# A change to a kernel

A Trainium2 kernel in raw Bass. Each change is traced through the code before it is run; then its result is given, and at the end why.

## The inputs

The reference program's inputs, by name, type and shape:

~~~text
x: float32 [32, 256, 128]
adj: float32 [32, 256, 256]
L0_gnn_e_weight: float32 [128, 128]
L0_gnn_Wx: float32 [128, 128]
L0_gnn_Wh: float32 [128, 128]
L0_gnn_b: float32 [128]
L0_ffn_Wq_pk: float32 [128, 1024]
L0_ffn_pk_keys: float32 [2, 128, 8, 64]
L0_ffn_Wq: float32 [128, 1024]
L0_ffn_keys_table: float32 [131072, 128]
L0_ffn_values_table: float32 [131072, 128]
L0_ffn_Wo: float32 [1024, 128]
~~~

## The kernel

This version passes the check below. Parts that the changes do not touch are left out, as marked.

~~~python
# ... lines 1 to 6 stand in the diff
NK = 128
NKV = NK * NK
TOP = 16
C = L // 128
EPS_LN, EPS_NORM = 1e-5, 1e-7
LOWEST = -3.0e38
REPLACED = -3.4e38
PAIRS = [(0, 1, 16), (1, 1, 8), (2, 1, 5), (3, 1, 4), (4, 1, 3), (5, 3, 2), (8, 8, 1)]
NC = sum(ni * nj for _, ni, nj in PAIRS)
assert NC == sum(TOP // (i + 1) for i in range(TOP))
SLOTS = 4
# ... lines 18 to 24 stand in the diff
    def up(self):
        self.value += 1
        return self.value
def build(nc, x, adj, we, wx, wh, bias, wqpk, pkeys, wq, kv, wo, out):
# ... lines 29 to 31 left out
    X = mybir.AxisListType.X
    ctx = ExitStack()
    with ctx:
        def sb(name, shape, dt=fp32):
            return ctx.enter_context(nc.sbuf_tensor(name, shape, dt))
        def sem(name):
            return ctx.enter_context(nc.semaphore(name))
        we_sb, wx_sb, wh_sb = (sb(n, [128, D]) for n in ("we_sb", "wx_sb", "wh_sb"))
        bias_sb = sb("bias_sb", [128, 1])
        wqpk_sb = sb("wqpk_sb", [128, 8, 128])
        keys_bd = sb("keys_bd", [128, 2, 4, 2, NK])
        wq_sb = sb("wq_sb", [128, H, D])
        wo_sb = sb("wo_sb", [128, H, D])
        ident = sb("ident", [128, 128])
        identb = sb("identb", [128, 128], bf16)
        maskb = sb("maskb", [128, 128], bf16)
        iota_i = sb("iota_i", [128, H * TOP], i32)
        iota_c = sb("iota_c", [128, NC])
        rowbase = sb("rowbase", [128, H, TOP])
# ... lines 51 to 62 stand in the diff
        v_flat = V[:, :, :, :].rearrange("p h c d -> p (h c) d")
        lnT_g = v_flat[:, 0:8, :].rearrange("p (g r) d -> p g r d", g=2)
# ... lines 65 to 71 stand in the diff
        x1 = sb("x1", [128, C, D])
        stats = sb("stats", [128, 6])
        mv = sb("mv", [128, 2])
        std = sb("std", [128, 1])
        rs = sb("rs", [128, 1])
        ln = sb("ln", [128, D])
# ... lines 78 to 90 left out
        h_ring = hot[:, :, :, :].rearrange("p a k n -> p (a k n)")[:, 0:2 * STEPS * B] \
            .rearrange("p (s b) -> p s b", b=B)
        rowf = sb("rowf", [128, H, TOP])
        idx = sb("idx", [128, C, H * TOP], u32)
        wexp = sb("wexp", [128, H, TOP])
        wsum = sb("wsum", [128, H])
        w = sb("w", [128, C, H, TOP])
        nmax = sb("nmax", [128, 2])
        rsum = sb("rsum", [128, 2])
        rrec = sb("rrec", [128, 2])
        P = sb("P", [128, 2, L])
        PT = sb("PT", [128, C, 128])
# ... lines 103 to 123 stand in the diff
        lnTg_ready = sem("lnTg_ready")
        beta_done = sem("beta_done")
        betag_ready = sem("betag_ready")
        agg_done = sem("agg_done")
        agg_ready = sem("agg_ready")
        h_ready = sem("h_ready")
        z_done = sem("z_done")
        h_copied = sem("h_copied")
        landed = [sem(f"landed{s}") for s in range(RING)]
        gate = sem("gate")
        ws_done = sem("ws_done")
        diag_ready = sem("diag_ready")
        idx_ready = sem("idx_ready")
# ... lines 137 to 150 left out
        mv_ready = sem("mv_ready")
        std_ready = sem("std_ready")
        ln_ready = sem("ln_ready")
        lnT_done = sem("lnT_done")
# ... lines 155 to 175 stand in the diff
                                     .rearrange("b (c p) m -> p (b c) m", p=128)).then_inc(adj_landed[g], 16)
            def store(n, c):
                sp.wait_ge(y_ready, n * 2 + (c + 2))
                sp.dma_start(out[bass.ds(n, 1), 128 * c:128 * c + 128, :].rearrange("b p d -> p (b d)"),
                             y[:, c, :]).then_inc(stored[c], 16)
            with sp.Fori(0, B) as n:
                for c in range(C):
                    store(n, c)
            for c in range(C):
                sp.wait_ge(stored[c], 16 * (B + 1))
        @block.gpsimd
        def _(pool):
            pool.memset(ident[:, :], 0.0).then_inc(consts, 1)
            pool.memset(identb[:, :], 0.0).then_inc(consts, 1)
            pool.memset(maskb[:, :], 0.0).then_inc(consts, 1)
            pool.memset(h_ring[:, 2 * STEPS - 1, :], 0.0).then_inc(consts, 1)
            pool.memset(eps[:, :], EPS_LN).then_inc(consts, 1)
            pool.iota(iota_i[:, :], pattern=[[NKV, H], [0, TOP]], base=0, channel_multiplier=0).then_inc(consts, 1)
            pool.wait_ge(consts, 3)
            for m in (ident, identb):
                pool.affine_select(out=m[:, :], in_=m[:, :], compare_op=ALU.not_equal, fill=1.0,
# ... lines 197 to 208 stand in the diff
                        pool.sem_inc(gate, 1)
                        for s in range(SLOTS):
                            col = h * TOP + k * SLOTS + s
                            pool.indirect_dma_start(
                                G[:, slot * SLOTS + s, :], None, kv,
                                bass.IndirectOffsetOnAxis(idx[:, c, col:col + 1], 0)).then_inc(landed[slot], 16)
            with pool.Fori(0, B) as n:
                for c in range(C):
                    gather(n, c)
# ... lines 218 to 240 stand in the diff
                    nc.scalar.activation(lnT_g[:, g].rearrange("p r d -> p (r d)"), bank[0][:, :],
                                         ACT.Copy).then_inc(lnTg_ready, 1)
                    act.wait_ge(norm_ready, i * 2 + (g + 1))
                    act.sem_inc(gate, 1)
                    act.wait_ge(beta_done, i * 2 + (g + 1))
# ... lines 246 to 264 stand in the diff
            def evac_attention(n, c, h):
                j = c * H + h
                act.wait_ge(pT_done, n * (C * H) + (j + 1))
                nc.scalar.activation(PT[:, 0:c + 1, :], pT_ps[:, 0:128 * (c + 1)].rearrange("p (a i) -> p a i", i=128),
                                     ACT.Copy).then_inc(pT_ready, 1)
                act.wait_ge(o_done, n * (C * H) + (j + 1))
                nc.scalar.activation(oT[:, :], o_ps[:, 0:128], ACT.Copy).then_inc(oT_ready, 1)
            def exponential(n, c, h):
                act.wait_ge(max_ready, n * (C * H) + (c * H + h + 1))
                nc.scalar.activation(P[:, h % 2, 0:128 * (c + 1)], score_ps[:, 0:128 * (c + 1)], ACT.Exp,
                                     bias=nmax[:, h % 2:h % 2 + 1],
                                     accum_out=rsum[:, h % 2:h % 2 + 1]).then_inc(exp_ready, 1)
# ... lines 277 to 284 stand in the diff
                    nc.scalar.activation(lnT[:, :], fill[1][:, 128:256], ACT.Copy).then_inc(lnT_ready, 1)
                    for f in range(2):
                        evac_fill(n, c, f, qpkT[:, 4 * f:4 * f + 4, :].rearrange("p a t -> p (a t)"))
                    for f in range(2):
                        evac_fill(n, c, 2 + f, qT[:, c, 4 * f:4 * f + 4, :].rearrange("p a t -> p (a t)"),
                                  float(D) ** -0.5)
# ... lines 291 to 361 stand in the diff
                pe.wait_ge(kv_ready, n * (2 * C * H) + (2 * j + 2))
                pe.sem_inc(gate, 1)
                for k in range(CHUNKS):
                    slot = (h % 2) * CHUNKS + k
# ... lines 366 to 374 stand in the diff
                pe.wait_ge(exp_ready, n * (C * H) + (j + 1))
                own = score_ps[:, 128 * c:128 * c + 128]
                nc.tensor.matmul(own, identb[:, :], maskb[:, :], start=True, stop=False)
                pe.wait_ge(kv_ready, n * (2 * C * H) + (2 * j + 4))
                last = nc.tensor.matmul(own, qT[:, c, h, :], KT[:, h, 128 * c:128 * c + 128], start=False, stop=True)
                if c:
                    last = nc.tensor.matmul(score_ps[:, 0:128], qT[:, c, h, :], KT[:, h, 0:128], start=True, stop=True)
                last.then_inc(scores_done, 1)
            def attention(n, c, h):
                j = c * H + h
                pe.wait_ge(p_ready, n * (C * H) + (j + 1))
                for a in range(c + 1):
                    last = nc.tensor.transpose(pT_ps[:, 128 * a:128 * a + 128], P[:, h % 2, 128 * a:128 * a + 128],
                                               ident[:, :])
                last.then_inc(pT_done, 1)
                pe.wait_ge(pT_ready, n * (C * H) + (j + 1))
                for a in range(c + 1):
                    last = nc.tensor.matmul(o_ps[:, 0:128], V[:, h, a, :], PT[:, a, :], start=(a == 0), stop=(a == c))
                last.then_inc(o_done, 1)
                if h == 0:
                    pe.wait_ge(y_ready, n * 2 + (c + 1))
                    pe.sem_inc(gate, 1)
                pe.wait_ge(oT_ready, n * (C * H) + (j + 1))
                last = nc.tensor.matmul(wo_ps[:, 0:128], oT[:, :], wo_sb[:, h, :], start=(h == 0), stop=(h == H - 1))
                if h == H - 1:
                    last.then_inc(wo_done, 1)
            def fill_bank(n, c, f, products):
                pe.wait_ge(fill_ready, n * (8 * C) + (8 * c + f + 1))
# ... lines 403 to 414 stand in the diff
                    for f in range(2):
                        fill_bank(n, c, f, [(slice(128 * a, 128 * a + 128), wqpk_sb[:, 4 * f + a, :], lnT[:, :])
                                            for a in range(4)])
                    for f in range(2):
                        fill_bank(n, c, 2 + f, [(slice(128 * a, 128 * a + 128), wq_sb[:, 4 * f + a, :], lnT[:, :])
                                                for a in range(4)])
                if step in (1, 2):
                    for hp in (2 * step - 2, 2 * step - 1):
# ... lines 423 to 443 stand in the diff
            chain = Count()
            def follow():
                dve.wait_ge(v_chain, chain.value)
            def clear_chain():
                follow()
# ... lines 449 to 514 stand in the diff
                dve.wait_ge(ws_done, n * (C * H * CHUNKS) + ((c * H + h - 1) * CHUNKS + RING))
                dve.sem_inc(gate, 1)
                nc.vector.tensor_tensor(diag[:, h % 2, :, :],
                                        ident_ps.unsqueeze(1).broadcast_to([128, TOP, 128]),
                                        w[:, c, h, :].unsqueeze(2).broadcast_to([128, TOP, 128]),
                                        ALU.mult).then_inc(diag_ready, 1)
# ... lines 521 to 524 left out
            def normalise(n, c, h):
                dve.wait_ge(exp_ready, n * (C * H) + (c * H + h + 2))
                nc.vector.reciprocal(rrec[:, h % 2:h % 2 + 1], rsum[:, h % 2:h % 2 + 1]).then_inc(v_chain, 1)
                chain.up()
                follow()
                nc.vector.tensor_scalar(P[:, h % 2, 0:128 * (c + 1)], P[:, h % 2, 0:128 * (c + 1)],
                                        rrec[:, h % 2:h % 2 + 1], None, ALU.mult).then_inc(p_ready, 1)
            def top16(jobs):
                marks = []
                for src, _, best, _ in jobs:
                    nc.vector.max(best[:, 0:8], src).then_inc(v_chain, 1)
                    marks.append(chain.up())
                for j, (src, rest, best, at) in enumerate(jobs):
                    dve.wait_ge(v_chain, marks[j])
                    nc.vector.match_replace(rest, best[:, 0:8], src, REPLACED).then_inc(v_chain, 1)
                    marks[j] = chain.up()
                    nc.vector.max_index(at[:, 0:8], best[:, 0:8], src).then_inc(v_chain, 1)
                    chain.up()
                for j, (_, rest, best, _) in enumerate(jobs):
                    dve.wait_ge(v_chain, marks[j])
                    nc.vector.max(best[:, 8:16], rest).then_inc(v_chain, 1)
                    marks[j] = chain.up()
                for j, (_, rest, best, at) in enumerate(jobs):
                    dve.wait_ge(v_chain, marks[j])
                    nc.vector.max_index(at[:, 8:16], best[:, 8:16], rest).then_inc(v_chain, 1)
                    chain.up()
            def layernorm(n, c):
# ... lines 552 to 554 left out
                dve.sem_inc(gate, 1)
                nc.vector.tensor_tensor(x1[:, c, :], x_all[:, bass.ds(n * 2 + c, 1), :].rearrange("p r d -> p (r d)"),
                                        fill[1][:, 0:128], ALU.add).then_inc(v_chain, 1)
                chain.up()
                follow()
                nc.vector.bn_stats(stats[:, :], x1[:, c, :]).then_inc(v_chain, 1)
# ... lines 561 to 564 left out
                nc.vector.reciprocal(rs[:, :], std[:, :]).then_inc(v_chain, 1)
                chain.up()
                follow()
                nc.vector.tensor_scalar(ln[:, :], x1[:, c, :], mv[:, 0:1], rs[:, :],
                                        ALU.subtract, ALU.mult).then_inc(ln_ready, 1)
            def half_keys(n, c, step):
                for hp in (2 * step - 2, 2 * step - 1):
                    dve.wait_ge(fill_ready, n * (8 * C) + (8 * c + 4 + hp + 3))
                    dve.sem_inc(gate, 1)
                    top16([(sims[:, hp, half, hh, :], spare[:, 2 * half + hh, :], S1[:, half, 2 * hp + hh, :],
                            I1[:, half, 2 * hp + hh, :]) for half in range(2) for hh in range(2)])
            def pairs(n, c):
                follow()
                nc.vector.tensor_tensor(I1f[:, 0], I1[:, 0], rowbase[:, :, :], ALU.add).then_inc(v_chain, 1)
                chain.up()
                nc.vector.tensor_scalar(I1f[:, 1], I1[:, 1], float(NK), None, ALU.mult).then_inc(v_chain, 1)
                chain.up()
                for dst, src in ((CV, S1), (CI, I1f)):
                    at = 0
                    if src is I1f:
                        follow()
                    for i0, ni, nj in PAIRS:
# ... lines 587 to 599 left out
                        nc.vector.tensor_tensor(o, a, b, ALU.add).then_inc(v_chain, 1)
                        chain.up()
                        at += ni * nj
                follow()
                for h0 in (0, 4):
                    top16([(CV[:, h, :], spare[:, h - h0, 0:NC], S2[:, h, :], P2[:, h, :])
                           for h in range(h0, h0 + 4)])
                follow()
                nc.vector.tensor_copy(P2f[:, :, :], P2[:, :, :]).then_inc(v_chain, 1)
# ... lines 609 to 615 stand in the diff
                nc.vector.tensor_tensor(
                    hot[:, :, :, :], P2f[:, hs, :].unsqueeze(3).broadcast_to(shape),
                    iota_c[:, :].unsqueeze(1).unsqueeze(1).broadcast_to(shape), ALU.is_equal).then_inc(v_chain, 1)
                chain.up()
                follow()
                nc.vector.tensor_tensor(hot[:, :, :, :], hot[:, :, :, :],
                                        CI[:, hs, :].unsqueeze(2).broadcast_to(shape), ALU.mult).then_inc(v_chain, 1)
                chain.up()
# ... lines 624 to 629 stand in the diff
                chain.up()
                follow()
                nc.vector.reciprocal(wsum[:, :], wsum[:, :]).then_inc(v_chain, 1)
                chain.up()
                follow()
                nc.vector.tensor_tensor(w[:, c, :, :], wexp[:, :, :],
# ... lines 636 to 642 stand in the diff
                if step in (1, 2):
# ... lines 644 to 686 stand in the diff
def kernel(**inputs):
    import numpy as _np
    import concourse.bacc as _bacc
    from concourse import mybir as _mybir
    from concourse.bass_utils import run_bass_kernel_spmd as _run
# ... lines 692 to 705 left out
~~~

## The check

Each version is built for the chip and then run in the instruction-level simulator with its race detector on. The run must end, and the outputs must be finite and agree with the reference within bounds. A version can fail by a data race, a semaphore race, a deadlock, NaN or inf, wrong values, a read of memory that it has not written, or a refusal by the build. The simulator fills memory that was never written with NaN and refuses most reads of bytes that still belong to an earlier tile.

## Change 1, to the kernel above

~~~diff
--- before.py
+++ after.py
@@ -1,6 +1,7 @@
 import concourse.bass as bass
 from concourse import mybir
 from contextlib import ExitStack
+import itertools
 B, L, D = 32, 256, 128
 H = 8
 DK = D // 2
@@ -18,7 +19,11 @@
 CHUNKS = TOP // SLOTS
 RING = 2 * CHUNKS
 STEPS = 16
+BLOCKS = L // STEPS
 assert STEPS * B == 512
+STEPS_START, STEPS_LN = 2, 2
+STEPS_BEFORE = 24
+STEPS_CHUNK = 6
 class Count:
     def __init__(self):
         self.value = 0
@@ -51,12 +56,8 @@
         eps = sb("eps", [128, 1])
         x_all = sb("x_all", [128, B * C, D])
         h_all = sb("h_all", [128, L, B])
-        xc_all = h_all[:, :, :].rearrange("p t b -> p (t b)").rearrange("p (r d) -> p r d", d=D)
-        rows = sb("rows", [128, (L + STEPS) * B])
-        G = rows[:, 0:RING * SLOTS * 2 * D].rearrange("p (s e) -> p s e", e=2 * D)
-        agg_all = rows[:, :].rearrange("p (t b) -> p t b", b=B)
+        G = sb("G", [128, RING * SLOTS, 2 * D])
         diag = sb("diag", [128, 2, TOP, 128])
-        sq = diag[:, :, :, :].rearrange("p a s n -> p a (s n)").rearrange("p a (r d) -> p a r d", d=D)
         KT = sb("KT", [128, H, L])
         V = sb("V", [128, H, C, D])
         adj_g = KT[:, :, :].rearrange("p (g r) m -> p g r m", g=2)
@@ -65,7 +66,8 @@
         beta_g = v_flat[:, 8:16, :].rearrange("p (g r) d -> p g r d", g=2)
         sims = sb("sims", [128, 4, 2, 2, NK])
         xn_g = sims[:, 0:2, :, :, :].rearrange("p g a b k -> p g (a b) k")
-        sums, mean, rstd = (sb(n, [128, B * C]) for n in ("sums", "mean", "rstd"))
+        x_stats = sb("x_stats", [128, B * C, 6])
+        mean, dmean, vsum, rstd = (sb(n, [128, B * C]) for n in ("mean", "dmean", "vsum", "rstd"))
         norm_g = sb("norm_g", [128, 2, 2 * C])
         rnorm_g = sb("rnorm_g", [128, 2, 2 * C])
         yT = sb("yT", [128, 128])
@@ -103,21 +105,22 @@
         oT = sb("oT", [128, 128])
         y = sb("y", [128, C, D])
         bank = [ctx.enter_context(nc.psum_tensor(f"bank{i}", [128, 512], fp32)) for i in range(8)]
-        kT_ps, v_ps, score_ps, pT_ps, wo_ps = bank[0:5]
+        kv_ps, score_ps, pT_ps, wo_ps = bank[0:4]
         o_ps = pT_ps[:, 256:512]
-        ident_ps = bank[5][:, 0:128]
+        ident_ps = bank[4][:, 0:128]
+        z_ps = bank[5:7]
         fill = bank[6:8]
         const_landed = sem("const_landed")
+        weights_landed = sem("weights_landed")
         x_landed = [sem(f"x_landed{q}") for q in range(4)]
         adj_landed = [sem(f"adj_landed{g}") for g in range(2)]
         consts = sem("consts")
+        bases_read = sem("bases_read")
         setup = sem("setup")
+        ident_copied = sem("ident_copied")
         v_chain = sem("v_chain")
-        centered = sem("centered")
-        squared = sem("squared")
         vars_ready = sem("vars_ready")
         std_all = sem("std_all")
-        adj_free = sem("adj_free")
         xn_ready = sem("xn_ready")
         norm_ready = sem("norm_ready")
         xnT_done = sem("xnT_done")
@@ -155,21 +158,21 @@
         lnT_ready = sem("lnT_ready")
         fill_done = sem("fill_done")
         fill_ready = sem("fill_ready")
-        pad_ready = sem("pad_ready")
         gaps = sem("gaps")
         gexp = sem("gexp")
-        N_CONST = 11
         NG = B // 2
         block = ctx.enter_context(nc.Block())
+        PLAN = [[0], [1], [2], [3], [4], [5], [], []]
+        FIRST_PLAN = [[], [], [], [], [0, 1], [2, 3], [4], [5]]
         @block.sync
         def _(sp):
             for q in range(4):
                 sp.dma_start(x_all[:, 16 * q:16 * q + 16, :],
                              x[8 * q:8 * q + 8].rearrange("b (c p) d -> p (b c) d", p=128)).then_inc(x_landed[q], 16)
-            sp.sem_inc(adj_free, 2)
+            sp.sem_inc(agg_done, 2)
             with sp.Fori(0, NG // 2) as i:
                 for g in range(2):
-                    sp.wait_ge(adj_free, i * 2 + (g + 1))
+                    sp.wait_ge(agg_done, i * 2 + (g + 1))
                     for k in range(2):
                         sp.dma_start(adj_g[:, g, 2 * k:2 * k + 2, :],
                                      adj[bass.ds(i * 4 + (2 * g + k), 1)]
@@ -197,12 +200,13 @@
                                    base=0, pattern=[[-1, 128]], channel_multiplier=1).then_inc(consts, 1)
             pool.affine_select(out=maskb[:, :], in_=maskb[:, :], compare_op=ALU.is_ge, fill=LOWEST,
                                base=0, pattern=[[-1, 128]], channel_multiplier=1).then_inc(consts, 1)
-            pool.wait_ge(setup, 1)
+            pool.wait_ge(bases_read, 1)
             pool.iota(iota_i[:, 0:NC], pattern=[[1, NC]], base=0, channel_multiplier=0).then_inc(consts, 1)
             def gather(n, c):
-                pool.wait_ge(idx_ready, n * 2 + (c + 1))
-                pool.sem_inc(gate, 1)
                 for h in range(H):
+                    if h % 2 == 0:
+                        pool.wait_ge(idx_ready, n * (C * H // 2) + ((c * H + h) // 2 + 1))
+                        pool.sem_inc(gate, 1)
                     for k in range(CHUNKS):
                         slot = (h % 2) * CHUNKS + k
                         pool.wait_ge(ws_done, n * (C * H * CHUNKS) + ((c * H + h) * CHUNKS + k + 1))
@@ -218,23 +222,12 @@
         @block.scalar
         def _(act):
             for dst, src in ((we_sb[:, :], we), (wx_sb[:, :], wx), (wh_sb[:, :], wh),
-                             (bias_sb[:, :], bias.rearrange("(p a) -> p a", a=1)),
-                             (wqpk_sb[:, :, :].rearrange("p a b -> p (a b)"), wqpk),
-                             (wq_sb[:, :, :].rearrange("p a b -> p (a b)"), wq),
-                             (wo_sb[:, :, :], wo.rearrange("(h p) d -> p h d", p=128))):
+                             (bias_sb[:, :], bias.rearrange("(p a) -> p a", a=1))):
                 act.dma_start(dst, src).then_inc(const_landed, 16)
-            act.wait_ge(setup, 3)
-            for half in range(2):
-                for hh in range(2):
-                    act.dma_start(keys_bd[DK * hh:DK * hh + DK, half, :, hh, :],
-                                  pkeys[DK * hh:DK * hh + DK, half]).then_inc(const_landed, 16)
             act.wait_ge(consts, 9)
-            nc.scalar.activation(ident_ps, ident[:, :], ACT.Copy).then_inc(setup, 1)
-            for q in range(4):
-                act.wait_ge(centered, q + 1)
-                nc.scalar.activation(sq[:, q % 2], xc_all[:, 16 * q:16 * q + 16, :], ACT.Square).then_inc(squared, 1)
-            act.wait_ge(vars_ready, 4)
-            nc.scalar.activation(mean[:, :], sums[:, :], ACT.Sqrt, bias=eps[:, :], scale=1.0 / D).then_inc(std_all, 1)
+            nc.scalar.activation(ident_ps, ident[:, :], ACT.Copy).then_inc(ident_copied, 1)
+            act.wait_ge(vars_ready, 1)
+            nc.scalar.activation(rstd[:, :], vsum[:, :], ACT.Sqrt, bias=eps[:, :], scale=1.0 / D).then_inc(std_all, 1)
             with act.Fori(0, NG // 2) as i:
                 for g in range(2):
                     act.wait_ge(xnT_done, i * 2 + (g + 1))
@@ -246,19 +239,36 @@
                     for r in range(2 * C):
                         nc.scalar.activation(beta_g[:, g, r, :], bank[1][:, 128 * r:128 * r + 128],
                                              ACT.Copy, scale=rnorm_g[:, g, r:r + 1]).then_inc(betag_ready, 1)
+            act.wait_ge(setup, 2)
+            for half in range(2):
+                for hh in range(2):
+                    act.dma_start(keys_bd[DK * hh:DK * hh + DK, half, :, hh, :],
+                                  pkeys[DK * hh:DK * hh + DK, half]).then_inc(weights_landed, 16)
+            for dst, src in ((wqpk_sb[:, :, :].rearrange("p a b -> p (a b)"), wqpk),
+                             (wq_sb[:, :, :].rearrange("p a b -> p (a b)"), wq),
+                             (wo_sb[:, :, :], wo.rearrange("(h p) d -> p h d", p=128))):
+                act.dma_start(dst, src).then_inc(weights_landed, 16)
+            act.wait_ge(const_landed, 64)
             act.sem_inc(h_copied, 2)
-            with act.Fori(0, L // STEPS // 2) as i:
+            with act.Fori(0, BLOCKS // 4) as i:
                 for k in range(2):
                     act.wait_ge(h_copied, i * 2 + (k + 1))
                     act.sem_inc(gate, 1)
                     for s in range(STEPS):
                         act.wait_ge(z_done, i * (2 * STEPS) + (k * STEPS + s + 1))
-                        nc.scalar.activation(h_ring[:, k * STEPS + s, :], bank[k][:, B * s:B * s + B],
+                        nc.scalar.activation(h_ring[:, k * STEPS + s, :], z_ps[k][:, B * s:B * s + B],
                                              ACT.Tanh, bias=bias_sb[:, :]).then_inc(h_ready, 1)
+            later_steps = iter(range(L // 2, L))
+            def recur(count):
+                for t in itertools.islice(later_steps, count):
+                    s = t % STEPS
+                    act.wait_ge(z_done, t + 1)
+                    nc.scalar.activation(h_all[:, t, :], z_ps[t // STEPS % 2][:, B * s:B * s + B],
+                                         ACT.Tanh, bias=bias_sb[:, :]).then_inc(h_ready, 1)
             def evac_kv(n, c, h):
                 u = C * H
-                for k, (dst, src) in enumerate(((KT[:, h, 128 * c:128 * c + 128], kT_ps[:, 0:128]),
-                                                (V[:, h, c, :], v_ps[:, 0:128]))):
+                for k, (dst, src) in enumerate(((KT[:, h, 128 * c:128 * c + 128], kv_ps[:, 0:128]),
+                                                (V[:, h, c, :], kv_ps[:, 128:256]))):
                     if k == 0:
                         act.wait_ge(ws_done, n * (u * CHUNKS) + ((c * H + h + 1) * CHUNKS + RING))
                     nc.scalar.activation(dst, src, ACT.Copy).then_inc(kv_ready, 1)
@@ -277,8 +287,10 @@
             def evac_fill(n, c, f, dst, scale=1.0):
                 act.wait_ge(fill_done, n * (8 * C) + (8 * c + f + 1))
                 nc.scalar.activation(dst, fill[f % 2][:, :], ACT.Copy, scale=scale).then_inc(fill_ready, 1)
-            def route(n, c, step):
+            def route(n, c, step, first=False):
                 if step == 0:
+                    if first:
+                        recur(STEPS_LN)
                     act.wait_ge(mv_ready, n * 2 + (c + 1))
                     nc.scalar.activation(std[:, :], mv[:, 1:2], ACT.Sqrt, bias=eps[:, :]).then_inc(std_ready, 1)
                     act.wait_ge(lnT_done, n * 2 + (c + 1))
@@ -291,71 +303,101 @@
                 if step in (1, 2):
                     for hp in (2 * step - 2, 2 * step - 1):
                         evac_fill(n, c, 4 + hp, sims[:, hp].rearrange("p a b k -> p (a b k)"))
-                if step == 5:
+                if step == 3:
                     act.wait_ge(gaps, n * 2 + (c + 1))
                     nc.scalar.activation(wexp[:, :, :], wexp[:, :, :], ACT.Exp).then_inc(gexp, 1)
-            def tile(n, c, nxt):
+            def tile(n, c, nxt, plan=PLAN, first=False):
                 for h in range(H):
+                    if first:
+                        recur(STEPS_CHUNK * CHUNKS)
                     evac_kv(n, c, h)
                     if h:
                         evac_attention(n, c, h - 1)
                     exponential(n, c, h)
                     if nxt is not None:
-                        route(*nxt, h)
+                        for step in plan[h]:
+                            route(*nxt, step)
                 evac_attention(n, c, H - 1)
-            for step in range(H):
-                route(0, 0, step)
+            recur(STEPS_START)
+            for step in range(3):
+                route(0, 0, step, first=True)
+            recur(STEPS - STEPS_START - STEPS_LN + STEPS_BEFORE // 2)
+            route(0, 0, 3)
+            recur(STEPS_BEFORE - STEPS_BEFORE // 2)
+            tile(0, 0, (0, 1), FIRST_PLAN, first=True)
             with act.Fori(0, B - 1) as n:
-                tile(n, 0, (n, 1))
                 tile(n, 1, (n + 1, 0))
-            tile(B - 1, 0, (B - 1, 1))
+                tile(n + 1, 0, (n + 1, 1))
             tile(B - 1, 1, None)
         @block.tensor
         def _(pe):
-            pe.wait_ge(const_landed, 16 * N_CONST)
+            pe.wait_ge(const_landed, 64)
             pe.wait_ge(consts, 10)
-            pe.wait_ge(setup, 4)
-            with pe.Fori(0, NG // 2) as i:
+            def transpose_x(i, g):
+                pe.wait_ge(xn_ready, i * (4 * C) + (2 * C * (g + 1)))
+                for r in range(2 * C):
+                    last = nc.tensor.transpose(bank[0][:, 128 * r:128 * r + 128], xn_g[:, g, r, :], ident[:, :])
+                last.then_inc(xnT_done, 1)
+            def beta(i, g):
+                pe.wait_ge(lnTg_ready, i * 2 + (g + 1))
+                for r in range(2 * C):
+                    last = nc.tensor.matmul(bank[1][:, 128 * r:128 * r + 128], lnT_g[:, g, r, :], we_sb[:, :],
+                                            start=True, stop=True)
+                last.then_inc(beta_done, 1)
+            def graph_product(i, g):
+                pe.wait_ge(agg_ready, i * 2 + (g + 1))
+                pe.sem_inc(gate, 1)
+                pe.wait_ge(betag_ready, i * (4 * C) + (2 * C * (g + 1)))
+                for k in range(2):
+                    for c in range(C):
+                        last = nc.tensor.matmul(bank[2 + g][:, L * k:L * k + L], beta_g[:, g, C * k + c, :],
+                                                adj_g[:, g, C * k + c, :], start=(c == 0), stop=(c == C - 1))
+                last.then_inc(agg_done, 1)
+            transpose_x(0, 0)
+            beta(0, 0)
+            with pe.Fori(0, NG // 2 - 1) as i:
                 for g in range(2):
-                    pe.wait_ge(xn_ready, i * 2 + (g + 1))
-                    for r in range(2 * C):
-                        last = nc.tensor.transpose(bank[0][:, 128 * r:128 * r + 128], xn_g[:, g, r, :], ident[:, :])
-                    last.then_inc(xnT_done, 1)
-                    pe.wait_ge(lnTg_ready, i * 2 + (g + 1))
-                    for r in range(2 * C):
-                        last = nc.tensor.matmul(bank[1][:, 128 * r:128 * r + 128], lnT_g[:, g, r, :], we_sb[:, :],
-                                                start=True, stop=True)
-                    last.then_inc(beta_done, 1)
-                    pe.wait_ge(agg_ready, i * 2 + (g + 1))
-                    pe.sem_inc(gate, 1)
-                    pe.wait_ge(betag_ready, i * (4 * C) + (2 * C * (g + 1)))
-                    for k in range(2):
-                        for c in range(C):
-                            last = nc.tensor.matmul(bank[2 + g][:, L * k:L * k + L], beta_g[:, g, C * k + c, :],
-                                                    adj_g[:, g, C * k + c, :], start=(c == 0), stop=(c == C - 1))
-                    last.then_inc(agg_done, 1)
+                    transpose_x(i + g, 1 - g)
+                    graph_product(i, g)
+                    beta(i + g, 1 - g)
+            transpose_x(NG // 2 - 1, 1)
+            graph_product(NG // 2 - 1, 0)
+            beta(NG // 2 - 1, 1)
+            graph_product(NG // 2 - 1, 1)
+            def input_product(bank_no, block):
+                nc.tensor.matmul(z_ps[bank_no][:, :], wx_sb[:, :],
+                                 h_all[:, bass.ds(block * STEPS, STEPS), :].rearrange("p t b -> p (t b)"),
+                                 start=True, stop=True)
             pe.wait_ge(agg_ready, NG + 2)
-            pe.wait_ge(pad_ready, 1)
-            nc.tensor.matmul(bank[0][:, :], wx_sb[:, :], agg_all[:, 0:STEPS, :].rearrange("p t b -> p (t b)"),
-                             start=True, stop=True)
+            input_product(0, 0)
             pe.sem_inc(h_ready, 1)
-            with pe.Fori(0, L // STEPS // 2) as i:
+            with pe.Fori(0, BLOCKS // 4) as i:
                 for k in range(2):
                     for s in range(STEPS):
                         pe.wait_ge(h_ready, i * (2 * STEPS) + (k * STEPS + s + 1))
-                        nc.tensor.matmul(bank[k][:, B * s:B * s + B], wh_sb[:, :],
+                        nc.tensor.matmul(z_ps[k][:, B * s:B * s + B], wh_sb[:, :],
                                          h_ring[:, (k * STEPS + s - 1) % (2 * STEPS), :],
-                                         start=False, stop=True,
-                                         skip_group_check=True).then_inc(z_done, 1)
+                                         start=False, stop=True, skip_group_check=True).then_inc(z_done, 1)
                         if s == 1:
-                            t0 = bass.ds((i * (2 * STEPS) + (k + 1) * STEPS) * B, STEPS * B)
-                            nc.tensor.matmul(bank[1 - k][:, :], wx_sb[:, :], rows[:, t0], start=True, stop=True)
+                            input_product(1 - k, i * 2 + (k + 1))
+            later_steps = iter(range(L // 2, L))
+            def recur(count):
+                for t in itertools.islice(later_steps, count):
+                    b, s = divmod(t, STEPS)
+                    pe.wait_ge(h_ready, t + 1)
+                    nc.tensor.matmul(z_ps[b % 2][:, B * s:B * s + B], wh_sb[:, :],
+                                     h_ring[:, 2 * STEPS - 1, :] if t == L // 2 else h_all[:, t - 1, :],
+                                     start=False, stop=True, skip_group_check=True).then_inc(z_done, 1)
+                    if s == 1 and BLOCKS // 2 < b < BLOCKS - 1:
+                        input_product((b + 1) % 2, b + 1)
+            pe.wait_ge(weights_landed, 7 * 16)
+            pe.wait_ge(setup, 2)
             pe.sem_inc(ws_done, RING)
             pe.sem_inc(kv_ready, 2)
             pe.sem_inc(exp_ready, 1)
             pe.sem_inc(y_ready, 1)
             pe.sem_inc(fill_ready, 2)
-            def weighted_sums(n, c, h):
+            def weighted_sums(n, c, h, first=False):
                 j = c * H + h
                 pe.wait_ge(diag_ready, n * (C * H) + (j + 1))
                 pe.sem_inc(gate, 1)
@@ -366,9 +408,12 @@
                     pe.wait_ge(landed[slot], n * (C * H // 2 * SLOTS * 16) + (j // 2 + 1) * SLOTS * 16)
                     for s in range(k * SLOTS, k * SLOTS + SLOTS):
                         at = (h % 2) * TOP + s
-                        ends = dict(start=(s == 0), stop=(s == TOP - 1))
-                        nc.tensor.matmul(kT_ps[:, 0:128], G[:, at, 0:D], diag[:, h % 2, s, :], **ends)
-                        last = nc.tensor.matmul(v_ps[:, 0:128], diag[:, h % 2, s, :], G[:, at, D:2 * D], **ends)
+                        nc.tensor.matmul(kv_ps[:, 0:128], G[:, at, 0:D], diag[:, h % 2, s, :],
+                                         start=(s == 0), stop=(s == TOP - 1), skip_group_check=True)
+                        last = nc.tensor.matmul(kv_ps[:, 128:256], diag[:, h % 2, s, :], G[:, at, D:2 * D],
+                                                start=False, stop=(s == TOP - 1), skip_group_check=True)
+                        if first and s % SLOTS < SLOTS - 1:
+                            recur(STEPS_CHUNK // (SLOTS - 1))
                     last.then_inc(ws_done, 1)
             def scores(n, c, h):
                 j = c * H + h
@@ -403,12 +448,14 @@
                 for at, lhsT, rhs in products:
                     last = nc.tensor.matmul(fill[f % 2][:, at], lhsT, rhs, start=True, stop=True)
                 last.then_inc(fill_done, 1)
-            def route(n, c, step):
+            def route(n, c, step, first=False):
                 if step == 0:
                     pe.wait_ge(fill_ready, n * (8 * C) + (8 * c + 2))
                     pe.sem_inc(gate, 1)
                     pe.wait_ge(yT_ready, n * 2 + (c + 1))
                     nc.tensor.transpose(fill[1][:, 0:128], yT[:, :], ident[:, :]).then_inc(yback_done, 1)
+                    if first:
+                        recur(STEPS_LN)
                     pe.wait_ge(ln_ready, n * 2 + (c + 1))
                     nc.tensor.transpose(fill[1][:, 128:256], ln[:, :], ident[:, :]).then_inc(lnT_done, 1)
                     pe.wait_ge(lnT_ready, n * 2 + (c + 1))
@@ -423,21 +470,30 @@
                         fill_bank(n, c, 4 + hp, [(slice(256 * half, 256 * half + 256), qpkT[:, 4 * half + hp, :],
                                                   keys_bd[:, half, hp, :, :].rearrange("p a k -> p (a k)"))
                                                  for half in range(2)])
-            def tile(n, c, nxt):
+            def tile(n, c, nxt, plan=PLAN, first=False):
                 for h in range(H):
-                    weighted_sums(n, c, h)
+                    weighted_sums(n, c, h, first)
                     scores(n, c, h)
                     if h:
                         attention(n, c, h - 1)
                     if nxt is not None:
-                        route(*nxt, h)
+                        if first and 0 in plan[h]:
+                            pe.wait_ge(h_ready, L + 1)
+                            pe.sem_inc(gate, 1)
+                        for step in plan[h]:
+                            route(*nxt, step)
                 attention(n, c, H - 1)
-            for step in range(H):
-                route(0, 0, step)
+            recur(STEPS_START)
+            for step in range(3):
+                route(0, 0, step, first=True)
+            recur(STEPS - STEPS_START - STEPS_LN)
+            pe.wait_ge(fill_ready, 8 + 2)
+            input_product(1, BLOCKS // 2 + 1)
+            recur(STEPS_BEFORE)
+            tile(0, 0, (0, 1), FIRST_PLAN, first=True)
             with pe.Fori(0, B - 1) as n:
-                tile(n, 0, (n, 1))
                 tile(n, 1, (n + 1, 0))
-            tile(B - 1, 0, (B - 1, 1))
+                tile(n + 1, 0, (n + 1, 1))
             tile(B - 1, 1, None)
         @block.vector
         def _(dve):
@@ -449,66 +505,80 @@
                 dve.sem_clear(v_chain)
                 chain.value = 0
             dve.wait_ge(consts, 6)
-            nc.vector.tensor_copy(rowbase[:, :, :].rearrange("p h k -> p (h k)"), iota_i[:, :]).then_inc(setup, 1)
-            nc.vector.memset(agg_all[:, L:L + STEPS, :], 0.0).then_inc(pad_ready, 1)
+            nc.vector.tensor_copy(rowbase[:, :, :].rearrange("p h k -> p (h k)"), iota_i[:, :]).then_inc(bases_read, 1)
             nc.vector.memset(keys_bd[:, 0, :, :, :], 0.0).then_inc(setup, 1)
             nc.vector.memset(keys_bd[:, 1, :, :, :], 0.0).then_inc(setup, 1)
             dve.wait_ge(consts, 10)
             nc.vector.tensor_copy(iota_c[:, :], iota_i[:, 0:NC]).then_inc(v_chain, 1)
             chain.up()
-            def variance(q):
-                dve.wait_ge(squared, q + 1)
-                nc.vector.reduce_sum(sums[:, 16 * q:16 * q + 16], sq[:, q % 2], axis=X).then_inc(vars_ready, 1)
             for q in range(4):
-                part = slice(16 * q, 16 * q + 16)
                 dve.wait_ge(x_landed[q], 16)
-                nc.vector.reduce_sum(mean[:, part], x_all[:, part, :], axis=X).then_inc(v_chain, 1)
-                chain.up()
-                follow()
-                nc.vector.tensor_scalar(mean[:, part], mean[:, part], 1.0 / D, None, ALU.mult).then_inc(v_chain, 1)
-                chain.up()
-                follow()
-                nc.vector.tensor_tensor(xc_all[:, part, :], x_all[:, part, :],
-                                        mean[:, part].unsqueeze(2).broadcast_to([128, 16, D]),
-                                        ALU.subtract).then_inc(centered, 1)
-                if q:
-                    variance(q - 1)
-            variance(3)
+                with dve.Fori(4 * q, 4 * q + 4) as i:
+                    for r in range(4):
+                        nc.vector.bn_stats(x_stats[:, bass.ds(i * 4 + r, 1), :].rearrange("p r s -> p (r s)"),
+                                           x_all[:, bass.ds(i * 4 + r, 1), :].rearrange("p r d -> p (r d)")
+                                           ).then_inc(v_chain, 1)
+            chain.value += B * C
+            follow()
+            mean_even, mean_odd = x_stats[:, :, 1], x_stats[:, :, 4]
+            nc.vector.tensor_tensor(dmean[:, :], mean_even, mean_odd, ALU.subtract).then_inc(v_chain, 1)
+            chain.up()
+            nc.vector.tensor_tensor(vsum[:, :], x_stats[:, :, 2], x_stats[:, :, 5], ALU.add).then_inc(v_chain, 1)
+            chain.up()
+            nc.vector.tensor_tensor(mean[:, :], mean_even, mean_odd, ALU.add).then_inc(v_chain, 1)
+            chain.up()
+            follow()
+            nc.vector.tensor_tensor(dmean[:, :], dmean[:, :], dmean[:, :], ALU.mult).then_inc(v_chain, 1)
+            chain.up()
+            nc.vector.tensor_scalar(mean[:, :], mean[:, :], 0.5, None, ALU.mult).then_inc(v_chain, 1)
+            chain.up()
+            follow()
+            nc.vector.scalar_tensor_tensor(vsum[:, :], dmean[:, :], D / 4.0, vsum[:, :],
+                                           ALU.mult, ALU.add).then_inc(vars_ready, 1)
             dve.wait_ge(std_all, 1)
-            nc.vector.reciprocal(rstd[:, :], mean[:, :]).then_inc(v_chain, 1)
+            nc.vector.reciprocal(rstd[:, :], rstd[:, :]).then_inc(v_chain, 1)
             chain.up()
             clear_chain()
             dve.sem_inc(agg_ready, 2)
-            with dve.Fori(0, NG // 2) as i:
+            def normalise_group(i, g):
+                for r in range(2 * C):
+                    row = bass.ds(i * 8 + (4 * g + r), 1)
+                    nc.vector.tensor_scalar(xn_g[:, g, r, :], x_all[:, row, :].rearrange("p r d -> p (r d)"),
+                                            mean[:, row], rstd[:, row], ALU.subtract, ALU.mult).then_inc(xn_ready, 1)
+                dve.wait_ge(adj_landed[g], i * 32 + 32)
+                nc.vector.reduce_sum(norm_g[:, g, :], adj_g[:, g, :, :], axis=X).then_inc(v_chain, 1)
+                chain.up()
+                follow()
+                nc.vector.tensor_scalar(norm_g[:, g, :], norm_g[:, g, :], EPS_NORM, None,
+                                        ALU.max).then_inc(v_chain, 1)
+                chain.up()
+                follow()
+                nc.vector.reciprocal(rnorm_g[:, g, :], norm_g[:, g, :]).then_inc(norm_ready, 1)
+            def evacuate_product(i, g):
+                dve.wait_ge(agg_done, i * 2 + (g + 3))
+                dve.sem_inc(gate, 1)
+                nc.vector.tensor_copy(
+                    h_all[:, :, bass.ds(i * 4 + 2 * g, 2)].rearrange("p t b -> p b t"),
+                    bank[2 + g][:, :].rearrange("p (b t) -> p b t", b=2)).then_inc(agg_ready, 1)
+            normalise_group(0, 0)
+            clear_chain()
+            with dve.Fori(0, NG // 2 - 1) as i:
                 for g in range(2):
-                    nc.vector.tensor_tensor(xn_g[:, g, :, :], xc_all[:, bass.ds(i * 8 + 4 * g, 4), :],
-                                            rstd[:, bass.ds(i * 8 + 4 * g, 4)].unsqueeze(2).broadcast_to([128, 4, D]),
-                                            ALU.mult).then_inc(xn_ready, 1)
-                    dve.wait_ge(adj_landed[g], i * 32 + 32)
-                    nc.vector.reduce_sum(norm_g[:, g, :], adj_g[:, g, :, :], axis=X).then_inc(v_chain, 1)
-                    chain.up()
-                    follow()
-                    nc.vector.tensor_scalar(norm_g[:, g, :], norm_g[:, g, :], EPS_NORM, None,
-                                            ALU.max).then_inc(v_chain, 1)
-                    chain.up()
-                    follow()
-                    nc.vector.reciprocal(rnorm_g[:, g, :], norm_g[:, g, :]).then_inc(norm_ready, 1)
-                    for k in ((), (0, 1))[g]:
-                        dve.wait_ge(agg_done, i * 2 + (k + 1))
-                        dve.sem_inc(gate, 1)
-                        nc.vector.tensor_copy(
-                            agg_all[:, 0:L, bass.ds(i * 4 + 2 * k, 2)].rearrange("p t b -> p b t"),
-                            bank[2 + k][:, :].rearrange("p (b t) -> p b t", b=2)).then_inc(agg_ready, 1)
-                        dve.sem_inc(adj_free, 1)
+                    normalise_group(i + g, 1 - g)
+                    evacuate_product(i, g)
                 clear_chain()
-            with dve.Fori(0, L // STEPS // 2) as i:
+            normalise_group(NG // 2 - 1, 1)
+            for g in range(2):
+                evacuate_product(NG // 2 - 1, g)
+            clear_chain()
+            with dve.Fori(0, BLOCKS // 4) as i:
                 for k in range(2):
                     dve.wait_ge(h_ready, i * (2 * STEPS) + (k + 1) * STEPS + 1)
                     dve.sem_inc(gate, 1)
                     nc.vector.tensor_copy(
                         h_all[:, bass.ds(i * (2 * STEPS) + k * STEPS, STEPS), :],
                         h_ring[:, k * STEPS:k * STEPS + STEPS, :]).then_inc(h_copied, 1)
-            dve.wait_ge(h_copied, L // STEPS + 2)
+            dve.wait_ge(h_copied, BLOCKS // 2 + 2)
             for c in range(C):
                 dve.sem_inc(stored[c], 16)
             def diagonal(n, c, h):
@@ -609,7 +679,7 @@
                 chain.up()
                 nc.vector.tensor_tensor(wexp[:, :, :], S2[:, :, :], S2[:, :, 0:1].broadcast_to([128, H, TOP]),
                                         ALU.subtract).then_inc(gaps, 1)
-            def table_rows(h0):
+            def table_rows(n, c, h0):
                 hs = slice(h0, h0 + 2)
                 shape = [128, 2, TOP, NC]
                 follow()
@@ -624,6 +694,9 @@
                 follow()
                 nc.vector.reduce_sum(rowf[:, hs, :], hot[:, :, :, :], axis=X).then_inc(v_chain, 1)
                 chain.up()
+                follow()
+                nc.vector.tensor_copy(idx[:, c, TOP * h0:TOP * h0 + 2 * TOP],
+                                      rowf[:, hs, :].rearrange("p h k -> p (h k)")).then_inc(idx_ready, 1)
             def weights(n, c):
                 dve.wait_ge(gexp, n * 2 + (c + 1))
                 nc.vector.reduce_sum(wsum[:, :], wexp[:, :, :], axis=X).then_inc(v_chain, 1)
@@ -636,7 +709,6 @@
                                         wsum[:, :].unsqueeze(2).broadcast_to([128, H, TOP]),
                                         ALU.mult).then_inc(v_chain, 1)
                 chain.up()
-                nc.vector.tensor_copy(idx[:, c, :], rowf[:, :, :].rearrange("p h k -> p (h k)")).then_inc(idx_ready, 1)
             def route(n, c, step):
                 if step == 0:
                     layernorm(n, c)
@@ -644,43 +716,44 @@
                     half_keys(n, c, step)
                 if step == 3:
                     pairs(n, c)
-                if step == 4:
-                    table_rows(0)
-                    table_rows(2)
-                if step == 5:
-                    table_rows(4)
-                    table_rows(6)
                     weights(n, c)
-            def tile(n, c, nxt):
+                if step in (4, 5):
+                    for h0 in (4 * step - 16, 4 * step - 14):
+                        table_rows(n, c, h0)
+            def tile(n, c, nxt, plan=PLAN, first=False):
                 for h in range(H):
                     if h:
                         normalise(n, c, h - 1)
                     if h < H - 1:
                         diagonal(n, c, h + 1)
-                    elif nxt is not None:
-                        follow()
-                        if c == 0:
-                            diagonal(n, 1, 0)
-                        else:
-                            diagonal(n + 1, 0, 0)
+                    elif nxt is not None and not first:
+                        diagonal(*nxt, 0)
                     row_max(n, c, h)
                     if nxt is not None:
-                        route(*nxt, h)
+                        if first and 0 in plan[h]:
+                            dve.wait_ge(h_ready, L + 1)
+                        for step in plan[h]:
+                            route(*nxt, step)
                 normalise(n, c, H - 1)
+                if first:
+                    diagonal(*nxt, 0)
                 dve.wait_ge(stored[c], n * 16 + 16)
                 dve.sem_inc(gate, 1)
                 dve.wait_ge(wo_done, n * 2 + (c + 1))
                 nc.vector.tensor_tensor(y[:, c, :], x1[:, c, :], wo_ps[:, 0:128], ALU.add).then_inc(y_ready, 1)
                 clear_chain()
-            for step in range(H):
+            dve.wait_ge(ident_copied, 1)
+            for step in range(4):
                 route(0, 0, step)
+            table_rows(0, 0, 0)
+            diagonal(0, 0, 0)
+            for h0 in (2, 4, 6):
+                table_rows(0, 0, h0)
             clear_chain()
-            dve.wait_ge(setup, 4)
-            diagonal(0, 0, 0)
+            tile(0, 0, (0, 1), FIRST_PLAN, first=True)
             with dve.Fori(0, B - 1) as n:
-                tile(n, 0, (n, 1))
                 tile(n, 1, (n + 1, 0))
-            tile(B - 1, 0, (B - 1, 1))
+                tile(n + 1, 0, (n + 1, 1))
             tile(B - 1, 1, None)
 _ORDER = ["x", "adj", "L0_gnn_e_weight", "L0_gnn_Wx", "L0_gnn_Wh", "L0_gnn_b", "L0_ffn_Wq_pk",
           "pk_keys_t", "L0_ffn_Wq", "key_value_rows", "L0_ffn_Wo"]
~~~

### Trace

1. Hunks in order.
 - Constants: BLOCKS=16 and the STEPS_* values.
 - Buffers: `rows`, `xc_all` and `sq` go. `G` stands alone, and `x_stats`, `dmean`, `vsum` are new.
 - Banks: `kv_ps`=0, `score_ps`=1, `pT_ps`=2, `wo_ps`=3, ident=4, `z_ps`=5,6, `fill`=6,7.
 - Semaphores: `weights_landed`, `bases_read`, `ident_copied` are new; `adj_free` is replaced by `agg_done`.
 - Pool: `idx_ready` is now counted per head pair.
 - ACT: late weight loads, and a recurrence split into ring steps and `recur`.
 - PE: skewed graph loop, `recur` inside `weighted_sums`, K and V sums in one bank.
 - DVE: `bn_stats`, `normalise_group`, `evacuate_product`, per-pair `idx` copies, earlier `weights`, plans, rotated tile loop.

2. Space. `rows` was 272*32*4 = 34816 bytes; `G` is 32*256*4 = 32768. `x_stats` adds 1536 and the net count of [128,64] vectors rises by one, 256. The total falls slightly. `hot` holds 2*16*50 = 1600 floats, so the 1024-float ring still fits.

3. Constants. `setup` now rises only by two memsets, and ACT waits for 2 before the `keys_bd` loads. `weights_landed` gets 4+3 DMAs = 112 = `7 * 16`. `const_landed` gets four = 64, awaited by PE and ACT. The tenth `consts` needs `bases_read`, which the DVE copy of `iota_i` gives. `eps` is inside the nine that ACT awaits.

4. Statistics. Loop q covers rows 16q to 16q+15; 4*4*4 = 64 increments match `chain.value += B * C`. Even and odd groups hold 64 elements each, so total M2 = M2e+M2o + 64*64/128*d² = +32d², which is `D / 4.0`. Mean is half the sum. Each dependent DVE read has a `follow()`; `rstd` passes through `std_all`, and `clear_chain` covers `mean` before its first use.

5. Graph skew. DVE order is groups (0,0), (0,1), evacuate (0,0), (1,0), evacuate (0,1), and so on. `xn_ready` reaches 8i+4(g+1), matching PE. Can `xn_g[0]` be rewritten before its transpose? `normalise_group(1,0)` follows `evacuate_product(0,0)`, whose `agg_done` wait of 3 follows that transpose. `bank[0]` is rewritten only after `beta` awaited `lnTg_ready`; `bank[1]` only after `graph_product` awaited `betag_ready`. Bank 2 for (1,0) needs `agg_ready` 3, the first evacuation over the initial 2. The last awaited count is 18 = 16+2.

6. `agg_done` replaces `adj_free`. Does PE completion also cover the DVE reduction of `adj_g`? PE awaited `betag_ready`, ACT awaited `norm_ready`, and that follows the reduction; it is covered. Could PE increments stand in for SP's initial 2? PE's first increment needs `adj_landed`, which follows that `sem_inc`, so no. SP's wait of 3 for the second load of slot 0 means product (0,0) is complete, and `adj_landed` 32 then 64 counts both DMAs of each pair.

7. First half of the recurrence, t=0..127. At i=0,k=0,s=1, block 1 goes to `z_ps[1]`; at i=3,k=1 block 8 goes to `z_ps[0]`. By s=1, `h_ready` shows ACT has read the whole other bank. DVE overwrites agg block b in `h_all` only after all h of b exist, hence after its input product. Ring reuse at i=1,k=0 awaits `h_copied` 3, the first copy.

8. Second half. t=128 reads ring entry 31, which is t=127; later steps read `h_all[:, t-1]`. `table_rows` overwrites the ring's `hot` only after `layernorm`. Lines of `layernorm` are left out, but `half_keys` waits on `fill_ready` from fills PE issued after t=128 and settles it alone. Block 8 uses bank 5 while the first route uses banks 6 and 7. Does block 9 hit a live fill in bank 6? `pe.wait_ge(fill_ready, 8 + 2)` precedes `input_product(1, 9)`, and 2 initial plus 8 evacuations make 10. Block 10 is issued at t=145 into bank 5, whose block 8 reads are finished; block 15 at t=225.

9. Step counts. PE: 2+2+12+24 = 40. ACT: 2+2+24+12 = 40. The tile gives 24 per head on each: PE 4 chunks*3*2, ACT 6*4. The remaining 88 steps end in h=3. The first plan runs step 0 at h=4, with PE and DVE awaiting `h_ready` 257, so bank 6 and `h_all` rows 128..255 are free and final. `yT` for (0,0) needs only rows 0..127, covered by `h_copied` 10 = 8+2.

10. Circular waits in the first tile. ACT reaches t=155, then awaits `gaps`; PE can run to t=167 regardless, and DVE's `gaps` needs only evacuated fills. ACT gives `gexp`, and DVE goes on to `idx` and diagonal 0. In h=0 PE needs `landed`, `diag_ready` and `h_ready`; ACT runs its 24 steps, evacuates K and V, and does the exponential. `recur` for h=1 starts after that, while PE only needs `kv_ready` for head 0. No cycle appears. At h=5 ACT waits for `gaps`, which DVE reaches after the already issued fills.

11. Shared K/V bank. At s=0 the K matmul has start=True. The Trainium skill, "PSUM — Partial Sum Buffer", states that this clears written bits of the whole bank on touched quadrants, all four here. V with start=False then overwrites columns 128:256 and later adds; K has its own bits set and adds. The next head awaits both evacuations by `kv_ready` 2j+2, so ACT is out of bank 0. Recurrence matmuls between them touch banks 5 and 6 only.

12. Indices. Four `idx_ready` per tile: (0,0) gives 1..4, (0,1) gives 5..8; Pool awaits 8n+(8c+h)//2+1. The columns are TOP*h0 to +32, exactly those of two heads. `idx[:, c]` is rewritten during the other c's tile, after all gathers of that c landed and were consumed.

13. The removed `follow()` before the next tile's diagonal: is `w` finished? `weights` comes in step 3, and `table_rows` starts with `follow()`, so it is, in both plans and the prologue. The first tile's late diagonal awaits `ws_done` 7*4+8 = 36, i.e. heads 0..6 complete, which PE reaches unaided. `ident_copied` precedes the first diagonal.

14. Rotation: (0,0), then (n,1),(n+1,0) for n=0..30, then (31,1): 64 tiles, matching the Pool and SP order. The riskiest access is block 9 in shared bank 6, closed by the `fill_ready` wait of 10; next is V without a start flag, closed by K's bank clear. No fault was found; the forecast is a pass, with some doubt for unseen lines.

Verdict before the run: it passes the check (chance of passing: 80 in 100).

### Result

The version passed the check.

## Why change 1 passed

A near version failed with a semaphore race:

~~~text
SemaphoreRace: Activation (I-1221) increments semaphore 109:setup from 3 to 4 and is not ordered after Pool (I-146)'s wait for it >= 1, which can be met by DVE (I-4631) (incremented it to 1) and also by this update: on hardware the wait may pass after either.
~~~

From that version to this one:

~~~diff
--- before.py
+++ after.py
@@ -116,5 +116,7 @@
         adj_landed = [sem(f"adj_landed{g}") for g in range(2)]
         consts = sem("consts")
+        bases_read = sem("bases_read")
         setup = sem("setup")
+        ident_copied = sem("ident_copied")
         v_chain = sem("v_chain")
         vars_ready = sem("vars_ready")
@@ -199,5 +201,5 @@
             pool.affine_select(out=maskb[:, :], in_=maskb[:, :], compare_op=ALU.is_ge, fill=LOWEST,
                                base=0, pattern=[[-1, 128]], channel_multiplier=1).then_inc(consts, 1)
-            pool.wait_ge(setup, 1)
+            pool.wait_ge(bases_read, 1)
             pool.iota(iota_i[:, 0:NC], pattern=[[1, NC]], base=0, channel_multiplier=0).then_inc(consts, 1)
             def gather(n, c):
@@ -224,5 +226,5 @@
                 act.dma_start(dst, src).then_inc(const_landed, 16)
             act.wait_ge(consts, 9)
-            nc.scalar.activation(ident_ps, ident[:, :], ACT.Copy).then_inc(setup, 1)
+            nc.scalar.activation(ident_ps, ident[:, :], ACT.Copy).then_inc(ident_copied, 1)
             act.wait_ge(vars_ready, 1)
             nc.scalar.activation(rstd[:, :], vsum[:, :], ACT.Sqrt, bias=eps[:, :], scale=1.0 / D).then_inc(std_all, 1)
@@ -238,5 +240,5 @@
                         nc.scalar.activation(beta_g[:, g, r, :], bank[1][:, 128 * r:128 * r + 128],
                                              ACT.Copy, scale=rnorm_g[:, g, r:r + 1]).then_inc(betag_ready, 1)
-            act.wait_ge(setup, 4)
+            act.wait_ge(setup, 2)
             for half in range(2):
                 for hh in range(2):
@@ -390,5 +392,5 @@
                         input_product((b + 1) % 2, b + 1)
             pe.wait_ge(weights_landed, 7 * 16)
-            pe.wait_ge(setup, 4)
+            pe.wait_ge(setup, 2)
             pe.sem_inc(ws_done, RING)
             pe.sem_inc(kv_ready, 2)
@@ -504,5 +506,5 @@
                 chain.value = 0
             dve.wait_ge(consts, 6)
-            nc.vector.tensor_copy(rowbase[:, :, :].rearrange("p h k -> p (h k)"), iota_i[:, :]).then_inc(setup, 1)
+            nc.vector.tensor_copy(rowbase[:, :, :].rearrange("p h k -> p (h k)"), iota_i[:, :]).then_inc(bases_read, 1)
             nc.vector.memset(keys_bd[:, 0, :, :, :], 0.0).then_inc(setup, 1)
             nc.vector.memset(keys_bd[:, 1, :, :, :], 0.0).then_inc(setup, 1)
@@ -741,5 +743,5 @@
                 nc.vector.tensor_tensor(y[:, c, :], x1[:, c, :], wo_ps[:, 0:128], ALU.add).then_inc(y_ready, 1)
                 clear_chain()
-            dve.wait_ge(setup, 4)
+            dve.wait_ge(ident_copied, 1)
             for step in range(4):
                 route(0, 0, step)
~~~

The easiest place to break is the set-up counter. The old kernel had `act.wait_ge(setup, 3)` before the `ident_ps` copy that increments `setup`, so all three DVE increments came first. The change moves that wait away, leaving ACT waiting only for `consts` 9.

In the near version the ident copy still increments `setup`, and Pool still waits for `setup` 1. The message names exactly this: Activation's increment "from 3 to 4" is not ordered after Pool's wait for 1, which DVE or this update can meet. In the simulated order it came fourth, but nothing forced that.

Pool's wait protects `iota_i[:, 0:NC]`, which it overwrites while DVE may still be copying `iota_i` into `rowbase`. An early ACT increment could release Pool and give wrong row bases (on a chip, not run).

Here `bases_read` has only the DVE copy as source, `ident_copied` only the ACT copy, and `setup` only two DVE memsets on one queue, awaited at their total of 2. The deciding rule, from the message: a wait must not be meetable by another engine's increment that nothing orders after it or after the increments it counts.

The trace in hindsight. The forecast was right. Step 3 comes nearest: it lists that `setup` "now rises only by two memsets" and that `bases_read` comes from the DVE copy. It never asks whether another engine's increment could meet Pool's wait, so the real risk is closed by count only.

Step 10 is false in "PE can run to t=167 regardless". ACT has then finished t=155, so `h_ready` is 1+156 = 157; PE can issue t=156 but needs 158 for t=157. No cycle follows, because the eight fills were already issued.

Steps 8 and 9 touch left-out `layernorm` lines; step 8 settles its point by `half_keys`, while step 9's claim on `yT` rests on them. The pass settles the doubt over unseen lines in the simulator only.

To carry over. When a change removes or moves a wait that stood before an increment of a semaphore shared by several engines, check each remaining low-threshold wait on that semaphore: could the freed increment now meet it instead of the intended producer?
